# A change to a kernel

A Trainium2 kernel in Tile. Each change is traced through the code before it is run; then its result is given, and at the end why.

## The inputs

From the reference program:

~~~python
kernel_name = 'mk_macaron_d1_jaxref_r8_7cb82f'
~~~

The reference program's inputs, by name, type and shape:

~~~text
L0_attn_x: float32 [1, 2048, 128]
L0_attn_norm1_g: float32 [128]
L0_attn_norm1_b: float32 [128]
L0_attn_qkv_w: float32 [384, 128]
L0_attn_proj_w: float32 [128, 128]
L0_attn_proj_b: float32 [128]
L0_attn_norm2_g: float32 [128]
L0_attn_norm2_b: float32 [128]
L0_attn_fc1_w: float32 [512, 128]
L0_attn_fc1_b: float32 [512]
L0_attn_fc2_w: float32 [128, 512]
L0_attn_fc2_b: float32 [128]
L0_ffn_Wqkv: float32 [6, 128, 3072]
L0_ffn_q_scale: float32 [6, 64]
L0_ffn_k_scale: float32 [6, 64]
L0_ffn_Wo: float32 [6, 1024, 128]
L0_ffn_ln_g: float32 [6, 128]
L0_ffn_ln_b: float32 [6, 128]
L0_ffn_W1: float32 [6, 128, 682]
L0_ffn_b1: float32 [6, 682]
L0_ffn_W2: float32 [6, 341, 128]
L0_ffn_b2: float32 [6, 128]
~~~

## The kernel

This version passes the check below. Parts that the changes do not touch are left out, as marked.

~~~python
from contextlib import ExitStack
import concourse.bass as bass
import concourse.tile as tile
from concourse import mybir
from concourse._compat import with_exitstack
F32 = mybir.dt.float32
BF16 = mybir.dt.bfloat16
AF = mybir.ActivationFunctionType
ALU = mybir.AluOpType
AX = mybir.AxisListType
PSUM = bass.MemoryType.PSUM
P = 128
N = 2048
DEPTH = 6
HEADS = 16
DH = 64
INNER = HEADS * DH
WIN = 32
CH = 512
NCH = N // CH
AC = 256
NAC = N // AC
SQ = 64
SK = SQ + WIN
STEPS = 4
DI = 341
# ... lines 27 to 30 left out
def kernel_body(ctx: ExitStack, tc: tile.TileContext, a: dict, out: bass.AP):
    nc = tc.nc
    const = ctx.enter_context(tc.tile_pool(name="const", bufs=1))
# ... lines 34 to 36 left out
    rot = const.tile([P, 2, 3, AC], F32, name="rot")
    nc.sync.dma_start(rot.rearrange("p s r t -> p (s r t)"), a["rot"])
    qks = const.tile([P, DEPTH, 2, 2], F32, name="qks")
    nc.sync.dma_start(qks.rearrange("p l s h -> p (l s h)"), a["qks"])
    band = const.tile([P, 2, SK], BF16, name="band")
# ... lines 42 to 46 left out
    ident, hmask, sel_r, rot_m = (sq_consts[:, i, :] for i in range(4))
    sel = const.tile([P, 5, 32], F32, name="sel")
    nc.sync.dma_start(sel, a["sel"])
    lvec = const.tile([P, DEPTH, 9], F32, name="lvec")
# ... lines 51 to 57 left out
    xa = const.tile([P, N + 1], F32, name="xa")
    xf = const.tile([P, N + 1], F32, name="xf")
    for t in (xa, xf):
# ... lines 61 to 64 left out
    def halves(t0, n):
        return ((slice(0, 64), slice(t0, t0 + n)), (slice(64, P), slice(t0 + 1, t0 + n + 1)))
    def mean_var(pool, ps, src, xc, nm):
        mean_ps = ps(f"mean_{nm}")
        nc.tensor.matmul(mean_ps, mean_w, src, start=True, stop=True)
        nc.vector.tensor_tensor(xc, src, mean_ps, ALU.subtract)
        sq = pool.tile([P, CH], F32, tag="lnsq", name=f"lnsq_{nm}", bufs=1)
        nc.scalar.activation(sq, xc, AF.Square)
        return sq
    def variances(sq, var):
        for j in range(4):
            nc.tensor.matmul(
                var[:, j : j + 1], sq[:, j * P : (j + 1) * P], mean_w[:, 0:1],
                start=True, stop=True,
            )
    def broadcast(ps, rstd, nm):
        rb = ps(f"rb_{nm}")
        for j in range(4):
            nc.tensor.matmul(
                rb[:, j * P : (j + 1) * P],
                rstd[:, j : j + 1].to_broadcast([P, P]),
                ident,
                start=True,
                stop=True,
            )
        return rb
    def layernorm(pool, ps, src, name, put):
        xc = pool.tile([P, N], F32, tag="xc", name=f"xc_{name}", bufs=1)
        var_ps = ps(f"var_{name}")
        for c in range(NCH):
            sq = mean_var(pool, ps, src(c), xc[:, c * CH : (c + 1) * CH], f"{name}_{c}")
            variances(sq, var_ps[:, 4 * c : 4 * c + 4])
        rstd = pool.tile([P, 4 * NCH], F32, tag="rstd", name=f"rstd_{name}", bufs=2)
        nc.scalar.activation(rstd, var_ps[:, 0 : 4 * NCH], AF.Sqrt, bias=eps_ln)
        nc.vector.reciprocal(rstd, rstd)
        for c in range(NCH):
            rb = broadcast(ps, rstd[:, 4 * c : 4 * c + 4], f"{name}_{c}")
            put(c, xc[:, c * CH : (c + 1) * CH], rb)
    def ffn_module(m, last):
        with ExitStack() as st:
            wp = st.enter_context(tc.tile_pool(name=f"w{m}", bufs=1))
            def load_qk(l, g):
                w = wp.tile([P, 4, P], F32, tag=f"wqk{g}", name=f"wqk{g}_{m}_{l}")
                nc.sync.dma_start(w, a["Wqk"][l].rearrange("p (g f) -> p g f", g=4)[:, g, :]
                                  .rearrange("p (u f) -> p u f", u=4))
                return w
            def load_v(l, j):
                w = wp.tile([P, CH], F32, tag=f"wv{j}", name=f"wv{j}_{m}_{l}")
                nc.sync.dma_start(w, a["Wv"][l, :, j * CH : (j + 1) * CH])
                return w
            def load_o(l):
                w = wp.tile([P, 8, P], F32, tag="wo", name=f"wo_{m}_{l}")
                nc.sync.dma_start(w, a["Wo"][l].rearrange("(c p) f -> p c f", p=P))
                return w
            def load_ffn(l):
                w1 = wp.tile([P, 2, DI], F32, tag="w1", name=f"w1_{m}_{l}")
                w2 = wp.tile([P, 3, P], F32, tag="w2", name=f"w2_{m}_{l}")
                nc.sync.dma_start(w1, a["W1"][l].rearrange("p (s f) -> p s f", s=2))
                nc.sync.dma_start(
                    w2[:, 0:2, :], a["W2"][l, 0 : 2 * P, :].rearrange("(c p) f -> p c f", p=P)
                )
                nc.sync.dma_start(w2[0:LASTI, 2, :], a["W2"][l, 2 * P : DI, :])
                return w1, w2
            wqk = [load_qk(0, g) for g in range(4)]
            wv = [load_v(0, j) for j in range(2)]
            wo = load_o(0)
            wf = load_ffn(0)
            with ExitStack() as ln:
                lp = ln.enter_context(tc.tile_pool(name=f"ln{m}", bufs=2))
                lps = ln.enter_context(tc.tile_pool(name=f"lps{m}", bufs=4, space=PSUM))
                def put(c, xc, rb):
                    for rows, cols in halves(c * CH, CH):
                        nc.vector.tensor_tensor(xa[rows, cols], xc[rows], rb[rows], ALU.mult)
                layernorm(
                    lp,
                    lambda nm: lps.tile([P, CH], F32, tag="s", name=nm),
                    lambda c: xo[:, c * CH : (c + 1) * CH],
                    f"o{m}",
                    put,
                )
            work = st.enter_context(tc.tile_pool(name=f"work{m}", bufs=2))
            ps_sim = st.enter_context(tc.tile_pool(name=f"ps_sim{m}", bufs=3, space=PSUM))
            ps_small = st.enter_context(tc.tile_pool(name=f"ps_small{m}", bufs=4, space=PSUM))
            ps_ss = st.enter_context(tc.tile_pool(name=f"ps_ss{m}", bufs=1, space=PSUM))
# ... lines 149 to 199 stand in the diff
                if g == 0:
                    d["ss"] = ps_ss.tile([P, CH], F32, tag="ss", name=f"ss_{d['nm']}")
                for u in range(4):
# ... lines 203 to 209 stand in the diff
                d = chunk(l, c)
                t, j = divmod(i, 2)
                ti = 2 * c + t
                nm = f"{d['nm']}_{i}"
                if j == 0:
                    d["v", t] = work.tile([P, INNER], F32, tag="v", name=f"v_{nm}", bufs=2)
                v = d["v", t]
                ps = small(f"pv_{nm}")
                nc.tensor.matmul(ps, xa[:, ti * P : (ti + 1) * P], wv[j], start=True, stop=True)
# ... lines 219 to 252 stand in the diff
                        nt[:, 32 * t : 32 * t + 32], ss[:, t * P : (t + 1) * P], sel[:, 4, :],
                        start=True, stop=True,
                    )
                n = work.tile([P, 2, 2, HEADS], F32, tag="n", name=f"n_{nm}", bufs=1)
# ... lines 257 to 262 stand in the diff
                d["rq"] = rq
                rk = rnk[c % 2]
                nc.vector.reciprocal(
# ... lines 266 to 272 stand in the diff
                for t in range(2):
# ... lines 274 to 292 stand in the diff
                if c == 0:
                    nc.gpsimd.memset(first, 0.0)
                    return
                ps = small(f"pk_{d['nm']}")
                ps3 = ps[:, 0 : 8 * WIN].rearrange("p (h t) -> p h t", h=8)
                nc.tensor.matmul(
# ... lines 299 to 305 stand in the diff
                mask = band[:, 0 if 2 * c + t == 0 else 1, :].unsqueeze(1).to_broadcast([P, 4, SK])
                sims = [ps_sim.tile([P, CH], F32, tag="sim", name=f"sim_{nm}_{p}") for p in range(2)]
                sims = [s[:, 0 : 4 * SK].rearrange("p (i k) -> p i k", k=SK) for s in sims]
                for par in range(2):
                    nc.tensor.matmul(
                        sims[par], ident_b, mask, start=True, stop=False, skip_group_check=True
                    )
                for i in range(4):
                    for s in range(2):
                        for par in range(2):
                            rows = slice(64 * par, 64 * par + 64)
                            at = t * P + SQ * s
                            nc.tensor.matmul(
                                sims[par][SQ * s : SQ * s + SQ, i, :],
                                d["hq"][rows, 4 * h8 + i, at : at + SQ],
# ... lines 321 to 328 stand in the diff
                        st8[:, 0, par, :], sims[par], AX.X, ALU.max, negate=True
                    )
# ... lines 331 to 351 stand in the diff
                if par == 0:
                    d["eT", step] = work.tile([SK, 8, P], F32, tag="eT", name=f"eT_{nm}")
                te = small(f"te_{nm}_{par}")
                te3 = te.rearrange("p (i q) -> p i q", q=P)
                for i in range(4):
                    nc.tensor.transpose(te3[0:SK, i, :], d["e", step][:, par, i, :], ident)
                nc.vector.tensor_copy(d["eT", step][:, 4 * par : 4 * par + 4, :], te3[0:SK])
            def values(l, c, step):
                d = chunk(l, c)
                t, h8 = divmod(step, 2)
                nm = f"{d['nm']}_{step}"
                if h8 == 0:
                    d["oT", t] = work.tile([P, 8, P], F32, tag="oT", name=f"oT_{nm}", bufs=3)
                av = small(f"av_{nm}")
                av3 = av.rearrange("p (i q) -> p i q", q=P)
                for i in range(4):
                    for s in range(2):
                        for par in range(2):
                            h = 8 * h8 + 2 * i + par
                            nc.tensor.matmul(
                                av3[64 * par : 64 * par + 64, i, SQ * s : SQ * s + SQ],
                                d["vs", t][s][:, h * DH : (h + 1) * DH],
                                d["eT", step][:, 4 * par + i, SQ * s : SQ * s + SQ],
# ... lines 375 to 398 stand in the diff
                sq = mean_var(work, small, xf[:, t0 : t0 + CH], xc, nm)
# ... lines 400 to 405 stand in the diff
                yield
                rb = broadcast(small, rstd, nm)
                nc.vector.tensor_tensor(xc, xc, rb, ALU.mult)
                nc.gpsimd.tensor_scalar(
# ... lines 410 to 415 stand in the diff
                    ps = [small(f"pf_{nm}_{j}_{s}") for s in range(2)]
                    for s in (1, 0):
                        nc.tensor.matmul(
                            ps[s][:r], w1[:, s, j * P : j * P + r], xc, start=True, stop=True
                        )
                    gate = work.tile([P, CH], F32, tag="gate", name=f"gate_{nm}_{j}", bufs=1)
                    nc.scalar.activation(
                        gate[:r], ps[1][:r], AF.Gelu, bias=lvec[:r, l, 6 + j : 7 + j]
                    )
                    nc.vector.scalar_tensor_tensor(
# ... lines 426 to 432 stand in the diff
                    nc.tensor.matmul(
                        y, w2[:r, j, :], h[:r, j, :], start=(j == 0), stop=(j == 2)
                    )
                for rows, cols in halves(t0, CH):
                    nc.vector.scalar_tensor_tensor(
                        xa[rows, cols], y[rows], lvec[rows, l, 2:3], xf[rows, cols],
                        ALU.add, ALU.add,
                    )
                if l + 1 == DEPTH:
                    at = slice(t0, t0 + CH)
                    for rows, cols in halves(t0, CH):
                        nc.vector.scalar_tensor_tensor(
                            xo[rows, at], xa[rows, cols], 0.5, xo[rows, at], ALU.mult, ALU.add
                        )
                    if last:
                        nc.sync.dma_start(out[:, at], xo[:, at])
# ... lines 449 to 493 stand in the diff
            work = st.enter_context(tc.tile_pool(name="workl", bufs=2))
            ps_small = st.enter_context(tc.tile_pool(name="ps_l", bufs=7, space=PSUM))
            ps_kv = st.enter_context(tc.tile_pool(name="ps_kv", bufs=1, space=PSUM))
            x = xa
            def small(name):
                return ps_small.tile([P, CH], F32, tag="small", name=name)
            wqkv = wp.tile([P, 3 * P], F32, name="wl_qkv")
            nc.sync.dma_start(wqkv, a["qkv_wT"])
            wproj = wp.tile([P, P], F32, name="wl_proj")
            nc.sync.dma_start(wproj, a["proj_wT"])
            wf1 = wp.tile([P, HID], F32, name="wl_fc1")
            nc.sync.dma_start(wf1, a["fc1_wT"])
            wf2 = wp.tile([P, HID // P, P], F32, name="wl_fc2")
            nc.sync.dma_start(wf2, a["fc2_wT"].rearrange("(c p) f -> p c f", p=P))
            qT = wp.tile([P, N], F32, name="wl_qT")
            def elu1(dst, src, n, nm):
                lo = work.tile([P, CH], F32, tag="lo", name=f"lo_{nm}")
                lo = lo[:, 0:n]
                nc.vector.tensor_scalar(lo, src, 0.0, None, ALU.min)
                nc.scalar.activation(lo, lo, AF.Exp)
                nc.vector.scalar_tensor_tensor(dst, src, 0.0, lo, ALU.max, ALU.add)
            def put0(c, xc, rb):
                nc.vector.tensor_tensor(x[:, c * CH : (c + 1) * CH], xc, rb, ALU.mult)
            layernorm(work, small, lambda c: xo[:, c * CH : (c + 1) * CH], "ol", put0)
            kv_ps = ps_kv.tile([P, CH], F32, tag="kv", name="kv_ps")
            def put1(c, xc, rb):
                hn = work.tile([P, CH], F32, tag="hn", name=f"hn1_{c}")
                nc.vector.tensor_tensor(hn, xc, rb, ALU.mult)
                nc.gpsimd.tensor_scalar(hn, hn, avec[:, 0:1], avec[:, 1:2], ALU.mult, ALU.add)
                ps = small(f"plq_{c}")
                nc.tensor.matmul(ps, wqkv[:, 0:P], hn, start=True, stop=True)
                elu1(qT[:, c * CH : (c + 1) * CH], ps, CH, f"q{c}")
                for j in range(4):
                    ps = small(f"plkv_{c}_{j}")
                    nc.tensor.matmul(
                        ps[:, 0 : 2 * P], hn[:, j * P : (j + 1) * P], wqkv[:, P : 3 * P],
                        start=True, stop=True,
                    )
                    k = work.tile([P, P], F32, tag="lk", name=f"lk_{c}_{j}")
                    elu1(k, ps[:, 0:P], P, f"k{c}_{j}")
                    v = work.tile([P, P + 1], F32, tag="lv", name=f"lv_{c}_{j}")
                    nc.gpsimd.memset(v[:, P : P + 1], 1.0)
                    nc.scalar.copy(v[:, 0:P], ps[:, P : 2 * P])
                    first, final = c == 0 and j == 0, c == NCH - 1 and j == 3
                    nc.tensor.matmul(kv_ps[:, 0 : P + 1], k, v, start=first, stop=final)
            layernorm(work, small, lambda c: x[:, c * CH : (c + 1) * CH], "l1", put1)
            kv = wp.tile([P, P], F32, name="wl_kv")
            nc.vector.tensor_tensor(kv, kv_ps[:, 0:P], hmask, ALU.mult)
            ksum = wp.tile([P, 1], F32, name="wl_ksum")
            nc.vector.tensor_copy(ksum, kv_ps[:, P : P + 1])
            km = wp.tile([P, P], F32, name="wl_km")
            nc.vector.tensor_scalar(km, hmask, ksum, None, ALU.mult)
            for c in range(NCH):
                cols = slice(c * CH, (c + 1) * CH)
                num, den = small(f"pln_{c}"), small(f"pld_{c}")
                nc.tensor.matmul(num, kv, qT[:, cols], start=True, stop=True)
                nc.tensor.matmul(den, km, qT[:, cols], start=True, stop=True)
                z = work.tile([P, CH], F32, tag="z", name=f"z_{c}")
                nc.vector.tensor_scalar(z, den, 1e-6, None, ALU.add)
                nc.vector.reciprocal(z, z)
                nc.vector.tensor_tensor(z, num, z, ALU.mult)
                y = small(f"ply_{c}")
                nc.tensor.matmul(y, wproj, z, start=True, stop=True)
                nc.vector.scalar_tensor_tensor(
                    x[:, cols], y, avec[:, 2:3], x[:, cols], ALU.add, ALU.add
                )
            def put2(c, xc, rb):
                cols = slice(c * CH, (c + 1) * CH)
                hn = work.tile([P, CH], F32, tag="hn", name=f"hn2_{c}")
                nc.vector.tensor_tensor(hn, xc, rb, ALU.mult)
                nc.gpsimd.tensor_scalar(hn, hn, avec[:, 3:4], avec[:, 4:5], ALU.mult, ALU.add)
                h = work.tile([P, HID // P, CH], F32, tag="lh", name=f"lh_{c}")
                for j in range(HID // P):
                    ps = small(f"pl1_{c}_{j}")
                    nc.tensor.matmul(ps, wf1[:, j * P : (j + 1) * P], hn, start=True, stop=True)
                    nc.scalar.activation(h[:, j, :], ps, AF.Gelu, bias=avec[:, 6 + j : 7 + j])
                y = small(f"pl2_{c}")
                for j in range(HID // P):
                    nc.tensor.matmul(
                        y, wf2[:, j, :], h[:, j, :], start=(j == 0), stop=(j == HID // P - 1)
                    )
                res = work.tile([P, CH], F32, tag="res", name=f"res_{c}")
                nc.vector.scalar_tensor_tensor(
                    res, y, avec[:, 5:6], x[:, cols], ALU.add, ALU.add
                )
                nc.gpsimd.tensor_tensor(xo[:, cols], xo[:, cols], res, ALU.add)
            layernorm(work, small, lambda c: x[:, c * CH : (c + 1) * CH], "l2", put2)
    def no_earlier():
        nc.gpsimd.memset(xa[64:P, 0:1], 0.0)
# ... lines 583 to 586 left out
def _shape_constants():
# ... lines 588 to 592 left out
    t = np.arange(AC, dtype=np.float64)[None, :]
    ang = inv[:, None] * t
    scale = base[:, None] ** ((t - AC // 2) / (WIN // 2))
    cos, sin = np.cos(ang), np.sin(ang)
    rot = np.stack(
        [
            np.stack([8.0 * cos * scale, 8.0 * sin * scale, -8.0 * sin * scale], 1),
            np.stack([cos / scale, sin / scale, -sin / scale], 1),
# ... lines 601 to 603 left out
    rot = np.tile(rot.reshape(32, -1), (4, 1)).astype(np.float32)
    back = base ** (AC / (WIN // 2))
    c, s = np.diag(back * np.cos(AC * inv)), np.diag(back * np.sin(AC * inv))
    one = np.block([[c, -s], [s, c]])
    rot_m = np.kron(np.eye(2), one)
    i, j = np.arange(SQ)[:, None], np.arange(SK)[None, :]
    near = (j >= i) & (j <= i + WIN)
    usual = np.concatenate([near, near], 0)
    first = np.concatenate([near & (j >= WIN), near], 0)
    band = np.where(np.stack([first, usual], 1), 0.0, -(2.0**100)).astype(ml_dtypes.bfloat16)
    r = np.arange(P)
    sel_r = (r[:, None] % 32 == r[None, :] // 32).astype(np.float64)
    squares = np.stack(
        [r[:, None] == r[None, :], r[:, None] // 8 == r[None, :] // 8, sel_r, rot_m], 1
# ... lines 618 to 624 left out
    return {
        "rot": rot,
# ... lines 627 to 631 left out
def _laid_out(i):
# ... lines 633 to 637 left out
    qk = w[:, :, : 2 * INNER].reshape(DEPTH, P, 2, 4, 4, 2, 32)
    a["Wqk"] = qk.transpose(0, 1, 3, 2, 5, 4, 6).reshape(DEPTH, P, 2 * INNER)
    a["Wv"] = w[:, :, 2 * INNER :]
    a["Wo"] = g["L0_ffn_Wo"]
    a["W1"], a["W2"] = g["L0_ffn_W1"], g["L0_ffn_W2"]
    qks = np.stack([g["L0_ffn_q_scale"], g["L0_ffn_k_scale"]], 1).reshape(DEPTH, 2, 2, 32)
    a["qks"] = np.tile(qks.transpose(3, 0, 1, 2).reshape(32, -1), (4, 1))
    b1 = np.zeros((DEPTH, 6, P), np.float32)
    for s in range(2):
        for j in range(3):
            r = P if j < 2 else LASTI
            at = s * DI + j * P
            b1[:, 3 * s + j, :r] = g["L0_ffn_b1"][:, at : at + r]
# ... lines 651 to 674 left out
~~~

## The check

Each version is built for the chip and then run in the instruction-level simulator with its race detector on. The run must end, and the outputs must be finite and agree with the reference within bounds. A version can fail by a data race, a semaphore race, a deadlock, NaN or inf, wrong values, a read of memory that it has not written, or a refusal by the build. The simulator fills memory that was never written with NaN and refuses most reads of bytes that still belong to an earlier tile. Tile gives a tile its slot at its first write; tiles of one tag take their slots in the order in which the code first writes them, while other ready work may be reordered; a deadlock over slots is found when the kernel is built.

## Change 1, to the kernel above

~~~diff
--- before.py
+++ after.py
@@ -149,51 +149,47 @@
             def small(name):
                 return ps_small.tile([P, CH], F32, tag="small", name=name)
             tabs = {}
-            def tables(l):
-                t = work.tile([P, 2, 4, AC], F32, tag="tab", name=f"tab_{m}_{l}")
-                for s in range(2):
-                    for i, (r, half) in enumerate(((0, 0), (1, 0), (2, 1), (0, 1))):
-                        nc.gpsimd.tensor_scalar(
-                            t[:, s, i, :], rot[:, s, r, :], qks[:, l, s, half : half + 1],
-                            None, ALU.mult,
-                        )
-                tabs[l] = t
+            def tables(l, s):
+                t = work.tile([P, 4, AC], F32, tag="tab", name=f"tab{s}_{m}_{l}", bufs=3)
+                for i, (r, half) in enumerate(((0, 0), (1, 0), (2, 1), (0, 1))):
+                    nc.gpsimd.tensor_scalar(
+                        t[:, i, :], rot[:, s, r, :], qks[:, l, s, half : half + 1], None, ALU.mult
+                    )
+                tabs[l, s] = t
             chunks = {}
             def chunk(l, c):
                 if (l, c) not in chunks:
                     chunks[l, c] = {"nm": f"{m}_{l}_{c}"}
                 return chunks[l, c]
-            def project(l, c, g):
+            def project(l, c, g, s):
                 d = chunk(l, c)
                 nm = f"{d['nm']}_{g}"
-                if g == 0:
-                    for s in "qk":
-                        d[s] = work.tile([P, 2, 4, AC], F32, tag=f"ab{s}", name=f"ab{s}_{nm}", bufs=1)
-                    d["sq"] = {}
+                if g == 0 and s == 0:
+                    d["q"] = work.tile([P, 2, 4, AC], F32, tag="abq", name=f"abq_{nm}", bufs=1)
+                if g % 2 == 0 and s == 1:
+                    d["k", g // 2] = work.tile(
+                        [P, 2, 2, AC], F32, tag="abk", name=f"abk_{nm}", bufs=3
+                    )
                 xs = xa[:, c * AC : (c + 1) * AC]
-                sqs = []
-                for s in range(2):
-                    ps = small(f"p{s}_{nm}")
-                    ps3 = ps.rearrange("p (u t) -> p u t", u=2)
-                    for u in range(2):
-                        nc.tensor.matmul(
-                            ps3[:, u, :], wqk[g][:, 2 * s + u, :], xs, start=True, stop=True
-                        )
-                    prod = work.tile([P, 2, 2, AC], F32, tag="prod", name=f"prod{s}_{nm}", bufs=2)
-                    nc.vector.tensor_tensor(
-                        prod,
-                        ps3.unsqueeze(2).to_broadcast([P, 2, 2, AC]),
-                        tabs[l][:, s].rearrange("p (u v) t -> p u v t", u=2),
-                        ALU.mult,
-                    )
-                    sq = work.tile([P, 2, AC], F32, tag="sq", name=f"sq{s}_{nm}", bufs=4)
-                    nc.scalar.activation(sq, ps3, AF.Square)
-                    sqs.append(sq)
-                    nc.gpsimd.tensor_tensor(
-                        d["qk"[s]][:, :, g, :], prod[:, 0], prod[:, 1], ALU.add
-                    )
-                d["sq"][g] = sqs
-                if c == NAC - 1 and l + 1 < DEPTH:
+                ps = small(f"p{s}_{nm}")
+                ps3 = ps.rearrange("p (u t) -> p u t", u=2)
+                for u in range(2):
+                    nc.tensor.matmul(
+                        ps3[:, u, :], wqk[g][:, 2 * s + u, :], xs, start=True, stop=True
+                    )
+                prod = work.tile([P, 2, 2, AC], F32, tag="prod", name=f"prod{s}_{nm}", bufs=2)
+                nc.vector.tensor_tensor(
+                    prod,
+                    ps3.unsqueeze(2).to_broadcast([P, 2, 2, AC]),
+                    tabs[l, s].rearrange("p (u v) t -> p u v t", u=2),
+                    ALU.mult,
+                )
+                sq = work.tile([P, 2, AC], F32, tag="sq", name=f"sq{s}_{nm}", bufs=4)
+                nc.scalar.activation(sq, ps3, AF.Square)
+                d["sq", g, s] = sq
+                to = d["q"][:, :, g, :] if s == 0 else d["k", g // 2][:, :, g % 2, :]
+                nc.gpsimd.tensor_tensor(to, prod[:, 0], prod[:, 1], ALU.add)
+                if c == NAC - 1 and s == 1 and l + 1 < DEPTH:
                     wqk[g] = load_qk(l + 1, g)
             def square_sums(l, c, g):
                 d = chunk(l, c)
@@ -203,7 +199,7 @@
                     nc.tensor.matmul(
                         d["ss"][32 * u : 32 * u + 32, 0:AC],
                         sel[:, g, :],
-                        d["sq"][g][u // 2][:, u % 2, :],
+                        d["sq", g, u // 2][:, u % 2, :],
                         start=(g == 0), stop=(g == 3),
                     )
             def values_proj(l, c, i):
@@ -219,34 +215,52 @@
                 nc.scalar.copy(v[:, j * CH : (j + 1) * CH], ps)
                 if c == NAC - 1 and t == 1 and l + 1 < DEPTH:
                     wv[j] = load_v(l + 1, j)
-                if j == 1:
-                    ve = work.tile([SK, INNER], F32, tag="ve", name=f"ve_{nm}", bufs=2)
-                    vo = work.tile([SK, INNER], F32, tag="vo", name=f"vo_{nm}", bufs=2)
-                    if ti == 0:
-                        nc.gpsimd.memset(ve[0:WIN, :], 0.0)
-                    else:
-                        vp = d["v", 0] if t else chunks[l, c - 1]["v", 1]
-                        nc.sync.dma_start(ve[0:WIN, :], vp[96:P, :])
-                    nc.sync.dma_start(ve[WIN:SK, :], v[0:64, :])
-                    nc.sync.dma_start(vo, v[WIN:P, :])
-                    d["vs", t] = (ve, vo)
-            def gather(l, c, s):
-                d = chunk(l, c)
-                off = 0 if s == "q" else WIN
-                h = work.tile([P, 8, off + AC], F32, tag=f"h{s}", name=f"h{s}_{d['nm']}")
-                d["h" + s] = h
+            def values_windows(l, c, t):
+                d = chunk(l, c)
+                ti = 2 * c + t
+                nm = f"{d['nm']}_{t}"
+                v = d["v", t]
+                ve = work.tile([SK, INNER], F32, tag="ve", name=f"ve_{nm}", bufs=2)
+                vo = work.tile([SK, INNER], F32, tag="vo", name=f"vo_{nm}", bufs=2)
+                if ti == 0:
+                    nc.gpsimd.memset(ve[0:WIN, :], 0.0)
+                else:
+                    vp = d["v", 0] if t else chunks[l, c - 1]["v", 1]
+                    nc.sync.dma_start(ve[0:WIN, :], vp[96:P, :])
+                nc.sync.dma_start(ve[WIN:SK, :], v[0:64, :])
+                nc.sync.dma_start(vo, v[WIN:P, :])
+                d["vs", t] = (ve, vo)
+            def gather_q(l, c):
+                d = chunk(l, c)
+                h = work.tile([P, 8, AC], F32, tag="hq", name=f"hq_{d['nm']}")
+                d["hq"] = h
                 for j in range(4):
                     for u in range(2):
                         r = 64 * (j % 2) + 32 * u
                         nc.sync.dma_start(
-                            h[r : r + 32, j // 2 :: 2, off:],
-                            d[s][32 * j : 32 * j + 32, u],
+                            h[r : r + 32, j // 2 :: 2, :], d["q"][32 * j : 32 * j + 32, u]
                         )
-            def norms(l, c):
+            def gather_k(l, c, g2):
+                d = chunk(l, c)
+                if g2 == 0:
+                    d["hk"] = work.tile([P, 8, WIN + AC], F32, tag="hk", name=f"hk_{d['nm']}")
+                for j in range(4):
+                    for u in range(2):
+                        r = 64 * (j % 2) + 32 * u
+                        first = 4 * g2 + j // 2
+                        nc.sync.dma_start(
+                            d["hk"][r : r + 32, first : first + 3 : 2, WIN:],
+                            d["k", g2][32 * j : 32 * j + 32, u],
+                        )
+            def norms_a(l, c):
                 d = chunk(l, c)
                 nm = d["nm"]
                 ss = work.tile([P, AC], F32, tag="ss", name=f"sss_{nm}", bufs=1)
                 nc.vector.tensor_copy(ss, d["ss"][:, 0:AC])
+                d["sss"] = ss
+            def norms_b(l, c):
+                d = chunk(l, c)
+                nm, ss = d["nm"], d["sss"]
                 nt = small(f"nt_{nm}")
                 for t in range(2):
                     nc.tensor.matmul(
@@ -257,6 +271,10 @@
                 nc.vector.tensor_scalar(
                     n.rearrange("p t s h -> p (t s h)"), nt[:, 0:64], 1e-24, None, ALU.max
                 )
+                d["n"] = n
+            def norms_c(l, c):
+                d = chunk(l, c)
+                nm, n = d["nm"], d["n"]
                 nc.scalar.activation(n, n, AF.Sqrt)
                 rq = work.tile([P, 2, HEADS], F32, tag="rq", name=f"rq_{nm}", bufs=2)
                 nc.vector.reciprocal(rq, n[:, :, 0, :])
@@ -266,7 +284,7 @@
                     rk.rearrange("p t (g r) -> p t g r", g=4)[:, :, :, 0:4],
                     n[:, :, 1, :].rearrange("p t (g j) -> p t g j", g=4),
                 )
-            def scale_keys(l, c):
+            def spread_norms(l, c):
                 d = chunk(l, c)
                 nm = d["nm"]
                 rt = small(f"rt_{nm}")
@@ -274,19 +292,22 @@
                     nc.tensor.transpose(rt[:, t * P : (t + 1) * P], rnk[c % 2][:, t, :], ident)
                 rts = work.tile([P, AC], F32, tag="rts", name=f"rts_{nm}", bufs=1)
                 nc.vector.tensor_copy(rts, rt[:, 0:AC])
-                for g2 in range(2):
-                    rs = [small(f"r_{nm}_{2 * g2 + i}") for i in range(2)]
-                    for i in range(2):
-                        rows = slice(32 * (2 * g2 + i), 32 * (2 * g2 + i) + 32)
-                        nc.tensor.matmul(
-                            rs[i][:, 0:AC], sel_r[rows, :], rts[rows, :], start=True, stop=True
-                        )
-                    for i in range(2):
-                        k = d["k"][:, :, 2 * g2 + i, :]
-                        nc.vector.tensor_tensor(
-                            k, k, rs[i][:, 0:AC].unsqueeze(1).to_broadcast([P, 2, AC]), ALU.mult
-                        )
-                gather(l, c, "k")
+                d["rts"] = rts
+            def scale_keys(l, c, g2):
+                d = chunk(l, c)
+                nm, rts = d["nm"], d["rts"]
+                rs = [small(f"r_{nm}_{2 * g2 + i}") for i in range(2)]
+                for i in range(2):
+                    rows = slice(32 * (2 * g2 + i), 32 * (2 * g2 + i) + 32)
+                    nc.tensor.matmul(
+                        rs[i][:, 0:AC], sel_r[rows, :], rts[rows, :], start=True, stop=True
+                    )
+                for i in range(2):
+                    k = d["k", g2][:, :, i, :]
+                    nc.vector.tensor_tensor(
+                        k, k, rs[i][:, 0:AC].unsqueeze(1).to_broadcast([P, 2, AC]), ALU.mult
+                    )
+                gather_k(l, c, g2)
             def earlier_keys(l, c):
                 d = chunk(l, c)
                 first = d["hk"][:, :, 0:WIN]
@@ -299,7 +320,7 @@
                     ps3, rot_m, chunks[l, c - 1]["hk"][:, :, AC:], start=True, stop=True
                 )
                 nc.scalar.copy(first, ps3)
-            def probabilities(l, c, step):
+            def similarities(l, c, step):
                 d = chunk(l, c)
                 t, h8 = divmod(step, 2)
                 nm = f"{d['nm']}_{step}"
@@ -321,8 +342,9 @@
                                 d["hk"][rows, 4 * h8 + i, at : at + SK],
                                 start=False, stop=True, skip_group_check=True,
                             )
-                e = work.tile([P, 2, 4, SK], F32, tag="e", name=f"e_{nm}", bufs=3)
+                d["sims", step] = sims
                 st8 = work.tile([P, 2, 2, 4], F32, tag="st8", name=f"st8_{nm}", bufs=3)
+                d["st8", step] = st8
                 rq = d["rq"][:, t, 8 * h8 : 8 * h8 + 8].rearrange("p (i r) -> p r i", r=2)
                 for par in range(2):
                     nc.vector.tensor_reduce(
@@ -331,21 +353,32 @@
                     nc.vector.tensor_tensor(
                         st8[:, 0, par, :], st8[:, 0, par, :], rq[:, par, :], ALU.mult
                     )
-                    for i in range(4):
-                        nc.scalar.activation(
-                            e[:, par, i, :], sims[par][:, i, :], AF.Exp,
-                            bias=st8[:, 0, par, i : i + 1],
-                            scale=rq[:, par, i : i + 1],
-                            accum_out=st8[:, 1, par, i : i + 1],
-                        )
+            def exponentials(l, c, step, par):
+                d = chunk(l, c)
+                t, h8 = divmod(step, 2)
+                if par == 0:
+                    d["e", step] = work.tile(
+                        [P, 2, 4, SK], F32, tag="e", name=f"e_{d['nm']}_{step}", bufs=3
+                    )
+                e, st8 = d["e", step], d["st8", step]
+                rq = d["rq"][:, t, 8 * h8 : 8 * h8 + 8].rearrange("p (i r) -> p r i", r=2)
+                for i in range(4):
+                    nc.scalar.activation(
+                        e[:, par, i, :], d["sims", step][par][:, i, :], AF.Exp,
+                        bias=st8[:, 0, par, i : i + 1],
+                        scale=rq[:, par, i : i + 1],
+                        accum_out=st8[:, 1, par, i : i + 1],
+                    )
+            def normalised(l, c, step):
+                d = chunk(l, c)
+                st8 = d["st8", step]
                 nc.vector.reciprocal(st8[:, 1], st8[:, 1])
-                ef = e.rearrange("p r i k -> p (r i) k")
+                ef = d["e", step].rearrange("p r i k -> p (r i) k")
                 nc.gpsimd.tensor_tensor(
                     ef, ef,
                     st8[:, 1].rearrange("p r i -> p (r i)").unsqueeze(2).to_broadcast([P, 8, SK]),
                     ALU.mult,
                 )
-                d["e", step] = e
             def transposed(l, c, step, par):
                 d = chunk(l, c)
                 nm = f"{d['nm']}_{step}"
@@ -375,24 +408,20 @@
                                 start=True, stop=True,
                             )
                 nc.scalar.copy(d["oT", t][:, 4 * h8 : 4 * h8 + 4, :], av3)
-            def output(l, c):
+            def output(l, c, t):
                 nonlocal wo
                 d = chunk(l, c)
-                y = small(f"y_{d['nm']}")
-                for t in range(2):
-                    for i in range(8):
-                        nc.tensor.matmul(
-                            y[:, t * P : (t + 1) * P], wo[:, i, :], d["oT", t][:, i, :],
-                            start=(i == 0), stop=(i == 7),
-                        )
-                for rows, cols in halves(c * AC, AC):
-                    nc.vector.tensor_tensor(xf[rows, cols], y[rows, 0:AC], xa[rows, cols], ALU.add)
-                if c == NAC - 1 and l + 1 < DEPTH:
+                y = small(f"y_{d['nm']}_{t}")
+                for i in range(8):
+                    nc.tensor.matmul(
+                        y[:, 0:P], wo[:, i, :], d["oT", t][:, i, :], start=(i == 0), stop=(i == 7)
+                    )
+                for rows, cols in halves(c * AC + t * P, P):
+                    nc.vector.tensor_tensor(xf[rows, cols], y[rows, 0:P], xa[rows, cols], ALU.add)
+                if t == 1 and c == NAC - 1 and l + 1 < DEPTH:
                     wo = load_o(l + 1)
-                chunks.pop((l, c - 2), None)
             def feed_forward(l, f):
                 nonlocal wf
-                w1, w2 = wf
                 nm = f"{m}_{l}_{f}"
                 t0 = f * CH
                 xc = work.tile([P, CH], F32, tag="xc", name=f"xc_{nm}", bufs=1)
@@ -400,6 +429,7 @@
                 yield
                 var = small(f"var_{nm}")
                 variances(sq, var)
+                yield
                 rstd = work.tile([P, 4], F32, tag="rstd", name=f"rstd_{nm}", bufs=2)
                 nc.scalar.activation(rstd, var[:, 0:4], AF.Sqrt, bias=eps_ln)
                 nc.vector.reciprocal(rstd, rstd)
@@ -410,6 +440,7 @@
                     xc, xc, lvec[:, l, 0:1], lvec[:, l, 1:2], ALU.mult, ALU.add
                 )
                 yield
+                w1, w2 = wf
                 h = work.tile([P, 3, CH], F32, tag="h", name=f"h_{nm}", bufs=1)
                 for j in range(3):
                     r = P if j < 2 else LASTI
@@ -426,7 +457,7 @@
                         h[:r, j, :], ps[0][:r], lvec[:r, l, 3 + j : 4 + j], gate[:r],
                         ALU.add, ALU.mult,
                     )
-                yield
+                    yield
                 y = small(f"yf_{nm}")
                 for j in range(3):
                     r = P if j < 2 else LASTI
@@ -449,45 +480,54 @@
                 elif f == NCH - 1:
                     wf = load_ffn(l + 1)
             plan = {}
-            def at(step, fn, *args):
-                plan.setdefault(step, []).append((fn, args))
+            def at(step, pos, fn, *args):
+                plan.setdefault(step, []).append((pos, len(plan[step]) if step in plan else 0, fn, args))
             def more(gen):
                 next(gen, None)
             per = STEPS * NAC
             for l in range(DEPTH):
                 for c in range(NAC):
                     t0 = per * l + STEPS * c
+                    if c == 0:
+                        at(t0 - 9, 46, tables, l, 0)
+                        at(t0 - 7, 46, tables, l, 1)
+                    for g in range(4):
+                        for s in range(2):
+                            at(t0 - 6 + g, 20 + 10 * s, project, l, c, g, s)
+                        at(t0 - 3 + g, 50, values_proj, l, c, g)
+                        at(t0 - 6 + g, 70, square_sums, l, c, g)
+                    for t in range(2):
+                        at(t0 - 2 + 2 * t, 62, values_windows, l, c, t)
+                    at(t0 - 2, 1, gather_q, l, c)
+                    at(t0 - 2, 2, norms_a, l, c)
+                    at(t0 - 2, 15, norms_b, l, c)
+                    at(t0 - 2, 65, norms_c, l, c)
+                    at(t0 - 1, 5, spread_norms, l, c)
+                    at(t0 - 1, 15, scale_keys, l, c, 0)
+                    at(t0 - 1, 35, scale_keys, l, c, 1)
+                    at(t0 - 1, 56, earlier_keys, l, c)
                     for s in range(STEPS):
-                        at(t0 + s, probabilities, l, c, s)
-            for l in range(DEPTH):
-                for c in range(NAC):
-                    t0 = per * l + STEPS * c
-                    if c == 0:
-                        at(max(t0 - 16, -8), tables, l)
-                    for g in range(4):
-                        at(t0 - 6 + g, project, l, c, g)
-                        at(t0 - 6 + g, values_proj, l, c, g)
-                        at(t0 - 5 + g, square_sums, l, c, g)
-                    at(t0 - 2, gather, l, c, "q")
-                    at(t0 - 2, norms, l, c)
-                    at(t0 - 1, scale_keys, l, c)
-                    at(t0 - 1, earlier_keys, l, c)
-                    for s in range(STEPS):
-                        at(t0 + s + 1, transposed, l, c, s, 0)
-                        at(t0 + s + 1, transposed, l, c, s, 1)
-                        at(t0 + s + 1, values, l, c, s)
-                    at(t0 + STEPS + 1, output, l, c)
+                        at(t0 + s, 10, similarities, l, c, s)
+                        at(t0 + s, 12, exponentials, l, c, s, 0)
+                        at(t0 + s, 25, exponentials, l, c, s, 1)
+                        at(t0 + s, 45, normalised, l, c, s)
+                        at(t0 + s + 1, 40, transposed, l, c, s, 0)
+                        at(t0 + s + 1, 41, transposed, l, c, s, 1)
+                        at(t0 + s + 1, 60, values, l, c, s)
+                    for t in range(2):
+                        at(t0 + 3 + 2 * t, 55, output, l, c, t)
                 for f in range(NCH):
                     gen = feed_forward(l, f)
-                    for i in range(5):
-                        at(per * l + 8 * f + 10 + i, more, gen)
-            order = [
-                square_sums, gather, norms, scale_keys, earlier_keys, probabilities,
-                tables, project, values_proj, transposed, output, more, values,
-            ]
-            for step in sorted(plan):
-                for fn, args in sorted(plan[step], key=lambda it: order.index(it[0])):
-                    fn(*args)
+                    t0 = per * l + 8 * f
+                    for step, pos in (
+                        (10, 57), (11, 57), (11, 66), (12, 57),
+                        (14, 57), (16, 57), (18, 57), (20, 57),
+                    ):
+                        at(t0 + step, pos, more, gen)
+            with tc.manual_schedule():
+                for step in sorted(plan):
+                    for _, _, fn, args in sorted(plan[step], key=lambda it: it[:2]):
+                        fn(*args)
     def linear_module():
         with ExitStack() as st:
             wp = st.enter_context(tc.tile_pool(name="wl", bufs=1))
~~~

### Trace

1. Hunks in order.
- `tables(l, s)`: one tile per side, tag `tab`, [P,4,AC], bufs=3.
- `project(l,c,g,s)`: split per side; `abk` becomes [P,2,2,AC], bufs=3; `d["sq", g, s]`; `wqk` reloaded at s==1.
- `square_sums`: new key.
- `values_windows` split off; `gather_q`, `gather_k`, `norms_a/b/c`.
- `spread_norms`, `scale_keys(l,c,g2)`.
- `similarities`, `exponentials`, `normalised`: `sim` tiles (3 banks) live across calls.
- `output(l,c,t)`: one `y` per t; `chunks.pop` removed.
- `feed_forward`: more yields; `w1, w2 = wf` moved; `var` in tag `small` (4 banks) now lives across a yield.
- Plan: new steps and positions; `tc.manual_schedule()`.

2. Space per partition. `tab`: 2×8 KiB = 16 KiB before, 3×4 = 12 KiB now. `abk`: 8 KiB before, 3×4 = 12 KiB now. The net change is zero. PSUM pools stay at 3+4+1 = 8 banks.

3. Indices. `gather_k`: `first = 4*g2 + j//2`, and slice `first:first+3:2` gives slots {0,2},{1,3},{4,6},{5,7}. The old mapping put g at j//2 + 2g; with g = 2·g2+i that is 4·g2 + j//2 + 2i. They match. `output`: `halves(c*AC + t*P, P)` with `y[:, 0:P]` covers the old columns. `tabs[l, s]` keeps `(u v)`.

4. Generator count. The yields are: after `mean_var`, after `variances`, after `rstd` (line 406), after the affine, and three in the j loop. That makes 7 yields and 8 segments, against 8 `more` entries at (10,57),(11,57),(11,66),(12,57),(14),(16),(18),(20). The last segment, which writes `xa`, runs at 32l+8f+20.

5. Does each reader of `xa`/`xf` come after its writer?
- Segment 1 at 8f+10, pos 57, reads `xf[:, t0:t0+CH]`. The last writer needed is `output(2f+1, t=1)` at 4(2f+1)+5 = 8f+9. In order.
- Layer l+1, chunk c, first reads `xa` at 32+4c−6. Chunks 0,1 (steps 26, 30) need f=0 (step 20). Chunks 6,7 (steps 50, 54) need f=3 (step 44). In order.
- Rows 64:P are shifted by one column. Column c·AC of those rows comes from the preceding tile, which is written earlier.
- The write of f covers rows 64:P up to column 512(f+1), the first column of chunk 2f+2. Chunk 2f+2 has t0 = 8f+8 and projects at 8f+2..8f+8. Its `output` reads columns from 512(f+1)+1 upward. Every read of the old value precedes 8f+20.

6. Weights with bufs=1. `w1, w2 = wf` runs in segment 5: step 32(l+1)+14 for f=0, after the reload in segment 8 of f=3 at 32l+44. For f=3 itself it runs at 38, before the reload. `wqk[g]` reloads at 28−6+g, after s=1, its last use; the next layer uses it at 26+g. `wv[j]` reloads for i=2,3 at steps 27, 28; the next uses are at 29, 30. `wo` reloads at step 33, pos 55; the next `output` is at 35. Each reader gets its own layer.

7. Feed-forward tiles with bufs=1 across overlapping f (period 8, span 10).
- `xc`(f) is last read in segment 7 at 8f+18, pos 57. `xc`(f+1) is written at 8(f+1)+10, pos 57, the same step and position. The tie-break is `len(plan[step])`, and f is inserted first, so segment 7 is traced first. For f=3 against the next layer's f=0, both are at step 42 and layer l is inserted first.
- `h`(f) is last read at 8f+20, and `h`(f+1) is first written at 8f+22.
- `lnsq` is written at +10 and read at +11.

No slot waits on a later reader.

8. `small`, 4 slots. `var` is written at (+11,57) and read at (+11,66). In between, `values` at pos 60 takes `av`, whose copy follows at once. `values_windows` (62) and `norms_c` (65) take none. Two are live at most. Step 11 is odd and `norms_c` falls on even steps. `scale_keys` and the j loop each hold two tiles, consumed within the call.

9. `sim`, 3 slots. Step s writes A, B at pos 10, reads A at pos 12 and B at pos 25. Step s+1 needs two slots, and both are released by instructions traced earlier. Nothing between pos 12 and 25 asks for `sim`.

10. SBUF lifetimes.
- `v` (bufs=2): v0(c) is written at t0−3, v1(c) at t0−1. v1(c−1) is last read by `values_windows(c,0)` at t0−2, pos 62, before v1(c) needs its slot. v0(c) is last read at (t0,62); v0(c+1) is written at t0+1.
- `values_windows(t)` runs at pos 62, after the j=1 half is written at pos 50 of the same step (t0−2, t0).
- `ve`/`vo` (bufs=2): set (c,0) lives t0−2..t0+2 (pos 60), and set (c,1) lives t0..t0+4 (pos 60). Set (c+1,0) is written at (t0+2,62), just after (c,0) is released at pos 60. Set (c+1,1) is written at (t0+4,62). Two slots suffice.
- `abq` (bufs=1): read at (t0−2,1), rewritten by the next chunk at (t0−2,20).
- `ps_ss`: read at (t0−2,2), rewritten at (t0−2,70).
- `abk`: k0(c) and k1(c) live to t0−1, k0(c+1) starts at t0−2, k1(c+1) at t0. Three at most.
- `tab`: (l,1) is written at 32l−7 while (l−1,0), last read at 32l−7, pos 20, is already released. Three at most. The first readers are at 32l−6.
- `hq`(c) lives t0−2..(t0+3,10), and `hq`(c+2) starts at t0+6.
- `hk`(c) starts at (t0−1,15). `hk`(c−2) is last read at t0−5 by both `similarities` and `earlier_keys(c−1)`. `earlier_keys` at pos 56 follows both gathers.
- `rq`(c) lives (t0−2,65)..t0+3, two at once.
- `e`, `st8`, `sq`, `oT` stay inside their counts: `oT`(t) lives from t0+1+2t to (t0+3+2t,55), after `values` at (t0+2+2t,60).
- `rnk[c % 2]`: written at (t0−2,65), read at (t0−1,5).

11. PSUM accumulation. `d["ss"]` keeps its group open over four steps in its own bank. The Trainium skill, "PSUM — Partial Sum Buffer", states that a starting matmul clears bits only in its own bank and quadrants; each u writes its own quadrant. The two row-tile matmuls in `scale_keys` write separate tiles `rs[0]`, `rs[1]`, hence separate banks. `output` now has one group per bank.

12. `tc.manual_schedule()`: the Trainium skill does not say what it does. Steps 5 to 10 show that trace order is a valid execution order: every slot is released by an earlier-traced instruction. Keeping that order therefore closes no cycle. Whether the call is accepted cannot be read from the printed lines.

13. Weighing. No fault follows from the printed lines. The riskiest new access is the write of `xc`(f+1) in the same step and position as the last read of `xc`(f). It is closed by the tie-break `len(plan[step]) if step in plan else 0` with `sorted(..., key=lambda it: it[:2])`. Next comes `ve` at pos 62 behind `values` at pos 60. The remaining risk is a refusal or slot deadlock under `tc.manual_schedule()`. The forecast is a pass.

Verdict before the run: it passes the check (chance of passing: 70 in 100).

### Result

The version passed the check. It also gave the right result on a Trainium2 chip.

## Why change 1 passed

A near version deadlocked:

~~~text
DeadlockException: Deadlock detected!
Tile w1_0_1_5698 (needed by I-5700, InstDMACopy from kernel.py::122) is waiting for a slot of tag 'w1' of pool 'w0' (bufs=1); all of that tag's slots are held by w1_0_0_108.
Tile v_0_1_4_0_5802 (needed by I-5805, InstTensorCopy from kernel.py::215) is waiting for a slot of tag 'v' of pool 'work0' (bufs=2); all of that tag's slots are held by v_0_1_3_0_5306, v_0_1_3_2_5574.
Tile te_0_1_3_1_0_5909 (needed by I-5910, InstMatmult from kernel.py::390) is waiting for a slot of tag 'small' of pool 'ps_small0' (bufs=4); all of that tag's slots are held by av_0_1_3_0_5818, p0_0_1_5_0_5887, p1_0_1_5_0_5900, pv_0_1_4_0_5803.
[cut]
~~~

From that version to this one:

~~~diff
--- before.py
+++ after.py
@@ -423,5 +423,4 @@
             def feed_forward(l, f):
                 nonlocal wf
-                w1, w2 = wf
                 nm = f"{m}_{l}_{f}"
                 t0 = f * CH
@@ -442,4 +441,5 @@
                 )
                 yield
+                w1, w2 = wf
                 h = work.tile([P, 3, CH], F32, tag="h", name=f"h_{nm}", bufs=1)
                 for j in range(3):
~~~

The weak place is the binding of the feed-forward weights across the layer boundary. Tags `w1` and `w2` have one slot each, and `wf = load_ffn(l + 1)` runs in the last segment of f=3, at step 32l+24+20 = 32l+44. The new plan moved this reload from step 32l+38 to 32l+44, while the next layer's f=0 still starts, as in the old plan, at 32(l+1)+10 = 32l+42.

In the near version `w1, w2 = wf` stands at the top of the generator, so layer 1, f=0 binds at step 42 and takes layer 0's tiles. It reads them at steps 46, 48, 50 and 52. The rule comes from the code and the message: a slot is freed only after the last reader of its tile. So the load traced at step 44 must wait for matmuls traced after it. The message names this pair: `w1_0_1_5698` waits for the slot held by `w1_0_0_108`. The waits on `v` and `small` are likely downstream, work of layer 1 queued behind the stalled load. The deadlock is found at build, so no program reaches a chip.

The original kernel had the same top line safely: all five `more` calls of f=3 ended at step 38, before 42.

The passing version binds in segment 5, at step 32+14 = 46, after the reload at 44, and f=3 binds at 38, before it.

The trace in hindsight. Step 6 decided it: "`w1, w2 = wf` runs in segment 5: step 32(l+1)+14 for f=0, after the reload in segment 8 of f=3 at 32l+44", which recounts as 46 after 44. 

Step 13 ranked the `xc` tie-break and `ve` as the riskiest places and left out the binding that the near version shows to be decisive.

Step 12 rested on the unprinted behaviour of `tc.manual_schedule()`; the result settles that the call is accepted and that no slot deadlock arises. Step 4 counted a `yield` printed as context. Step 10 rested on the left-out allocation of `rnk`.

To carry over. When a schedule is stretched so that one layer's stages overlap the next layer's, work out for each rebound weight name with a single slot the step at which the name is read and the step at which it is reloaded. A binding taken before the reload and used after it holds the old tile's slot against the new load.
